# A change to a kernel

A Trainium2 kernel in raw Bass. Each change is traced through the code before it is run; then its result is given, and at the end why.

## The inputs

From the reference program:

~~~python
kernel_name = 'mk_seq_preln_d4_jaxref_r8_d32b67'
~~~

The reference program's inputs, by name, type and shape:

~~~text
L0_attn_hidden_states: float32 [2, 1024, 128]
L0_attn_w_attn: float32 [128, 384]
L0_attn_b_attn: float32 [384]
L0_attn_w_proj: float32 [128, 128]
L0_attn_b_proj: float32 [128]
L0_ffn_w_gate: int32 [384, 128]
L0_ffn_w_up: int32 [384, 128]
L0_ffn_w_down: int32 [128, 384]
L1_attn_Wq: float32 [128, 128]
L1_attn_bq: float32 [128]
L1_attn_Wk: float32 [128, 128]
L1_attn_bk: float32 [128]
L1_attn_Wv: float32 [128, 128]
L1_attn_bv: float32 [128]
L1_ffn_base_W: float32 [128, 128]
L1_ffn_base_b: float32 [128]
L1_ffn_shared_A: float32 [16, 128]
L1_ffn_shared_B: float32 [128, 16]
L1_ffn_routed_A: float32 [6, 16, 128]
L1_ffn_routed_B: float32 [6, 128, 16]
L1_ffn_router_W: float32 [6, 128]
L1_ffn_router_b: float32 [6]
L2_attn_Wq: float32 [128, 128]
L2_attn_bq: float32 [128]
L2_attn_Wk: float32 [128, 128]
L2_attn_bk: float32 [128]
L2_attn_Wv: float32 [128, 128]
L2_attn_bv: float32 [128]
L2_attn_Wo: float32 [128, 128]
L2_attn_bo: float32 [128]
L2_ffn_gate_w: float32 [128, 8]
L2_ffn_w1: float32 [8, 128, 256]
L2_ffn_b1: float32 [8, 256]
L2_ffn_w2: float32 [8, 256, 128]
L2_ffn_b2: float32 [8, 128]
L2_ffn_ln_g: float32 [8, 128]
L2_ffn_ln_b: float32 [8, 128]
L3_attn_W_qkv: float32 [128, 3072]
L3_attn_RF: float32 [16, 64, 64]
L3_attn_W_out: float32 [1024, 128]
L3_attn_b_out: float32 [128]
L3_ffn_gate_w: float32 [8, 128]
L3_ffn_w1: float32 [8, 512, 128]
L3_ffn_w2: float32 [8, 128, 512]
L3_ffn_w3: float32 [8, 512, 128]
~~~

## The kernel

This version passes the check below. Parts that the changes do not touch are left out, as marked.

~~~python
import collections
import itertools
from contextlib import ExitStack
import numpy as np
import concourse.bass as bass
from concourse import mybir
F32 = mybir.dt.float32
BF16 = mybir.dt.bfloat16
F32R = mybir.dt.float32r
I32 = mybir.dt.int32
ALU = mybir.AluOpType
ACT = mybir.ActivationFunctionType
AX = mybir.AxisListType
P = 128
B, S, D = 2, 1024, 128
T = B * S
NT = T // P
CH = 512
NC = T // CH
TPC = CH // P
# ... lines 21 to 28 stand in the diff
        self.nc, self.m, self.k, self.before, self.biased, self.counted = nc, m, k, before, biased, counted
# ... lines 30 to 36 stand in the diff
        return NC * self.biased + c + 1
    def split_xnT(self):
        self.split = tuple(self.m.rounded.take(name, [P, T], F32R) for name in ("x_high", "x_low"))
        self.m.splits += 1
        return self.split
    def split_value(self, c):
        return NC * self.splits_before + c + 1
    def loads(self, n):
        area = self.k % 2
        self.m.loads[area] += n
        return self.m.loaded[area], 16 * self.m.loads[area]
    def done(self, c):
        return NC * self.counted + c + 1
    def after(self, dve, c):
        self.statistics(dve, c)
        if c and self.early:
            self.normalise(dve, c - 1)
    def vector(self, dve):
        while self.counted_stats < NC:
            self.statistics(dve, self.counted_stats)
        while self.counted_xn < NC:
            self.normalise(dve, self.counted_xn)
    def statistics(self, dve, c):
        nc, m = self.nc, self.m
        assert c == self.counted_stats
        self.counted_stats += 1
        dve.wait_ge(*self.before.ready[c])
        for t in range(c * TPC, (c + 1) * TPC):
            last = nc.vector.bn_stats(m.stats[:, t, :], m.x[:, t, :])
        last.then_inc(m.ln_var, 1)
        dve.wait_ge(m.ln_var, 2 * self.value(c) - 1)
        for t in range(c * TPC, (c + 1) * TPC):
            last = nc.vector.bn_aggr(m.meanvar[:, t, :], m.stats[:, t, :])
        last.then_inc(m.ln_var, 1)
    def normalise(self, dve, c):
        nc, m = self.nc, self.m
        self.counted_xn += 1
        dve.wait_ge(m.ln_rstd, 2 * self.value(c))
        for t in range(c * TPC, (c + 1) * TPC):
            last = nc.vector.tensor_scalar(m.xn[:, t, :], m.x[:, t, :], m.meanvar[:, t, 0:1],
                                           m.rstd[:, t:t + 1], ALU.subtract, ALU.mult)
        last.then_inc(m.ln_xn, 1)
    def gpsimd(self, pool, bias):
# ... lines 80 to 91 stand in the diff
                high, low = self.split
                pool.wait_ge(m.x_high_set, self.split_value(c))
# ... lines 94 to 99 stand in the diff
            pool.wait_ge(m.consts_in, 16 * (2 + len(BIASES)))
        xs = m.x[:, c * TPC:(c + 1) * TPC, :]
        pool.wait_ge(m.ln_xn, self.value(c))
# ... lines 103 to 113 stand in the diff
            if n >= len(self.banks):
                pe.wait_ge(m.ln_xnT, self.value(n - len(self.banks)))
            for j in range(TPC):
                last = nc.tensor.transpose(m.ps[:, self.banks[n % len(self.banks)], j * P:(j + 1) * P], m.xn[:, n * TPC + j, :], m.ident[:, :])
            last.then_inc(m.ln_turned, 1)
            self.turned += 1
        pe.wait_ge(m.ln_xnT, self.value(c))
        if self.split:
            pe.wait_ge(m.x_low_set, self.split_value(c))
    def copy_xnT(self, act, c):
        nc, m = self.nc, self.m
        while self.copied < min(c + 1, NC):
            n = self.copied
            act.wait_ge(m.ln_turned, self.value(n))
            nc.scalar.activation(m.xnT[:, n * CH:(n + 1) * CH], m.ps[:, self.banks[n % len(self.banks)], :], ACT.Copy).then_inc(m.ln_xnT, 1)
            if self.split:
                act.wait_ge(m.ln_xnT, self.value(n))
                nc.scalar.activation(self.split[0][:, n * CH:(n + 1) * CH], m.xnT[:, n * CH:(n + 1) * CH], ACT.Copy).then_inc(m.x_high_set, 1)
            self.copied += 1
def l0_attn(nc, m, A, sem, sb, norm):
    H, HD, PAD, GH = 16, 8, 32, 4
    G = H // GH
    UNITS = B * G
    TB = S // P
# ... lines 138 to 155 left out
    before = sb("l0a_before", [P, 2, P], BF16)
# ... lines 157 to 193 left out
    def probs(g):
        i = g % RING
        return m.xnT[:, :].rearrange("p (h n) -> p h n", h=GH) if i == 0 else ring[:, i - 1, :, :]
# ... lines 197 to 205 left out
    def pieces_at():
        at = {}
        for u in range(1, UNITS):
# ... lines 209 to 212 left out
            for h, t in zip(range(first, end), span):
                gone += t
                while n < NP and (spent + cost[n] / 2) * sum(span) <= gone * sum(cost):
# ... lines 216 to 218 left out
            assert n == NP
# ... lines 220 to 261 left out
    BANK, FREED, EXPS = {}, {}, {}
# ... lines 263 to 288 left out
    def sync(sp):
# ... lines 290 to 295 left out
        sp.dma_start(before[:, :, :], A["L0_attn_before"]).then_inc(w_in, 16)
# ... lines 297 to 344 left out
    def gpsimd(pool):
        pool.wait_ge(w_in, w_all)
        nc.gpsimd.tensor_scalar(logw[:, :], weight[:, :], 1e-30, None, ALU.max).then_inc(log_steps, 1)
        pool.wait_ge(log_steps, 2)
        nc.gpsimd.tensor_scalar(logw[:, :], logw[:, :], 1 / SCALE, None, ALU.mult).then_inc(log_steps, 1)
        nc.gpsimd.tensor_scalar(masked[:, :], weight[:, :], 0.0, -1e30, ALU.is_le, ALU.mult).then_inc(log_steps, 1)
        pool.wait_ge(log_steps, 4)
        nc.gpsimd.tensor_tensor(logw[:, :], logw[:, :], masked[:, :], ALU.add).then_inc(log_steps, 1)
        pool.wait_ge(log_steps, 6)
        nc.gpsimd.tensor_tensor(log_low, logw[:, :], log_high.bitcast(F32), ALU.subtract).then_inc(log_steps, 1)
        for u in range(UNITS):
            for n in range(NG):
                for p in range(2):
                    if u * HALVES + 2 * n + p in BY_POOL:
                        weigh(pool, u, n, p)
    def tensor(pe):
        pe.wait_ge(w_in, w_all)
        for c in range(NC):
            norm.wait_xnT(pe, c)
            for j in range(2):
# ... lines 365 to 367 left out
                nc.tensor.matmul(m.ps[:, n % 4, :], w[:, j, :], m.xnT[:, c * CH:(c + 1) * CH], start=True, stop=True).then_inc(p_mm, 1)
            if c:
                pe.wait_ge(v_set, c)
            for t in range(c * TPC, (c + 1) * TPC):
                mm = nc.tensor.matmul(m.ps[:, 4, t % TPC * P:(t % TPC + 1) * P], m.xnT[:, t * P:(t + 1) * P], w[:, 2, :], start=True, stop=True)
# ... lines 373 to 380 left out
        def scores_by_query(u, n):
# ... lines 382 to 388 left out
            if kind == "diagonal":
                for e in range(2):
                    nc.tensor.matmul(m.ps[:, bank + e, :], identb[:, :], before[:, 0, :].unsqueeze(1).broadcast_to([P, TPC, P]),
                                     start=True, stop=False, skip_group_check=True)
                for i in range(TPC):
                    b = slice((at * TPC + i) * P, (at * TPC + i + 1) * P)
                    for e in range(2):
                        rows = slice(HALF * e, HALF * e + STACKED)
                        mm = nc.tensor.matmul(m.ps[:, bank + e, i * P:(i + 1) * P], qs[rows, u % BUFS, pair, b], ks[rows, u % BUFS, pair, b],
                                              start=False, stop=True, skip_group_check=True)
            else:
                wd = piece_width(n)
                for e in range(2):
                    rows = slice(HALF * e, HALF * e + STACKED)
# ... lines 403 to 411 left out
        def scores_by_key(u, at):
# ... lines 413 to 421 left out
            for e in range(2):
                rows = slice(HALF * e, HALF * e + LONG)
# ... lines 424 to 434 left out
            if with_mask:
                for e in range(2):
                    nc.tensor.matmul(m.ps[:, BANK[h, e], wd - P:wd], identb[:, :], before[:, 1, :], start=False, stop=True,
# ... lines 438 to 477 left out
    def scalar(act):
        def high(n):
            cs = slice(n // 2 % 2 * CH, (n // 2 % 2 + 1) * CH)
# ... lines 481 to 484 left out
            nc.scalar.activation(parts[:, 0, n % 2, cs], m.ps[:, n % 4, :], ACT.Identity, bias=bqk[:, n % 2:n % 2 + 1]).then_inc(high_set, 1)
        def mid(n):
            cs = slice(n // 2 % 2 * CH, (n // 2 % 2 + 1) * CH)
# ... lines 488 to 530 left out
    def vector(dve, after):
        def left_of_high(n):
            c = n // 2
            cs = slice(c % 2 * CH, (c % 2 + 1) * CH)
# ... lines 535 to 540 left out
        for n in range(2 * NC):
            c = n // 2
            cs = slice(c % 2 * CH, (c % 2 + 1) * CH)
# ... lines 544 to 554 left out
        dve.wait_ge(m.ln_xnT, norm.value(NC - 1))
        nc.vector.memset(m.ps[:, 7, :], 0.0).then_inc(cleared, 1)
        def maximum(u, n):
# ... lines 558 to 560 left out
            heads = slice(2 * pair, 2 * pair + 2)
# ... lines 562 to 584 left out
        def divide(u, qc):
# ... lines 586 to 588 left out
            turned = m.ps[:, BANK["turn_num", u, qc], :].rearrange("p (t h e) -> p t h e", h=GH, e=PAD)
            r = rec[:, k % 2, :].rearrange("p (t h) -> p t h", h=GH)
            nc.vector.reciprocal(r, turned[:, :, :, HD]).then_inc(rec_set, 1)
            dve.wait_ge(rec_set, k + 1)
            t0 = b * TB + qc * TPC
            nc.vector.tensor_tensor(o[:, t0:t0 + TPC, g * GH * HD:(g + 1) * GH * HD].rearrange("p t (h e) -> p t h e", e=HD),
                                    turned[:, :, :, 0:HD], r.unsqueeze(3).broadcast_to([P, TPC, GH, HD]), ALU.mult).then_inc(o_set, 1)
# ... lines 596 to 612 left out
    return Part([(x_done, norm.done(c)) for c in range(NC)], tensor=tensor, vector=vector, scalar=scalar, gpsimd=gpsimd, sync=sync,
                before_norm={"gpsimd": set_ones}, bias="L0_attn_b_proj")
def l0_ffn(nc, m, A, sem, sb, norm):
# ... lines 616 to 636 left out
    def tensor(pe):
        def gates(c):
            norm.wait_xnT(pe, c)
            cs = slice(c * CH, (c + 1) * CH)
# ... lines 641 to 683 left out
    return Part([(x_done, norm.done(c)) for c in range(NC)], tensor=tensor, vector=vector, scalar=scalar, sync=sync,
                before_norm={"scalar": widen})
def l1_attn(nc, m, A, sem, sb, norm):
# ... lines 687 to 695 left out
    bias = sb("l1a_bias", [P, 5, D])
# ... lines 697 to 708 left out
    def sync(sp):
# ... lines 710 to 714 left out
        sp.dma_start(bias[:, 0, :], A["L1_attn_bkv"][0:1, :].broadcast_to([P, D])).then_inc(w_in, 16)
        sp.dma_start(bias[:, 1, :], A["L1_attn_bkv"][1:2, :].broadcast_to([P, D])).then_inc(w_in, 16)
        sp.dma_start(bias[:, 4, :], A["L1_attn_bkv"][1:2, :].broadcast_to([P, D])).then_inc(w_in, 16)
# ... lines 718 to 729 left out
    def take_rotated(act):
        act.wait_ge(rot_mm, 1)
        nc.scalar.activation(w[:, 2:4, :].rearrange("p a b -> p (a b)"), m.ps[:, 0, 0:2 * P], ACT.Copy)
        nc.scalar.activation(bias[:, 2:4, :].rearrange("p a b -> p (a b)"), m.ps[:, 0, 2 * P:4 * P], ACT.Copy).then_inc(rot_set, 1)
    def tensor(pe):
        pe.wait_ge(rot_set, 1)
        for n, t in enumerate(ORDER):
# ... lines 737 to 741 left out
            nc.tensor.matmul(m.ps[:, n % 4, 0:width], m.xnT[:, t * P:(t + 1) * P], cols, start=True, stop=True).then_inc(mm_done, 1)
    def scalar(act):
        norm.copy_xnT(act, NC - 1)
        for half in range(2):
            act.wait_ge(step, STEPS * half + 4)
            nc.scalar.activation(ex[:, :, :], sc[:, :, :], ACT.Exp, scale=SCALE).then_inc(exps, 1)
    STEPS = 11
    def vector(dve, after):
        count = [0]
        def then(ins):
            ins.then_inc(step, 1)
            count[0] += 1
            dve.wait_ge(step, count[0])
        for n, t in enumerate(ORDER):
            dve.wait_ge(mm_done, n + 1)
            dst, k, b0 = (kv0[:, t, :, :], 2, 0) if t < HB else (qkv1[:, t - HB, :, :], 3, 2)
            nc.vector.tensor_tensor(dst, m.ps[:, n % 4, 0:k * D].rearrange("p (a d) -> p a d", d=D), bias[:, b0:b0 + k, :],
                                    ALU.add).then_inc(taken, 1)
        for half in range(2):
            dve.wait_ge(taken, 8 * half + 8)
            hs = slice(half * TPC, (half + 1) * TPC)
# ... lines 763 to 787 left out
            assert count[0] == STEPS * (half + 1)
        after(dve, 2)
        after(dve, 3)
    return Part([(x_done, 1), (x_done, 2), (step, STEPS), (step, 2 * STEPS)], tensor=tensor, vector=vector, scalar=scalar, sync=sync,
                before_norm={"vector": widen, "tensor": rotate, "scalar": take_rotated})
def l1_ffn(nc, m, A, sem, sb, norm):
    E, R = 6, 16
# ... lines 795 to 809 left out
    h_set, turned, hT_set = sem("l1f_h_set"), sem("l1f_turned"), sem("l1f_hT_set")
# ... lines 811 to 815 left out
    def tensor(pe):
        pe.wait_ge(w_in, w_all)
        for c in range(NC):
            norm.wait_xnT(pe, c)
            for j in range(TPC):
                t = c * TPC + j
                mm = nc.tensor.matmul(m.ps[:, c, j * W:(j + 1) * W], m.xnT[:, t * P:(t + 1) * P], wa[:, :], start=True, stop=True)
            mm.then_inc(h_mm, 1)
        norm.wait_xnT(pe, NC - 1)
        for c in range(NC + 1):
            if c < NC:
# ... lines 827 to 831 left out
                mm.then_inc(turned, 1)
            if c:
# ... lines 834 to 837 left out
                for j in range(TPC):
                    t = b * TPC + j
                    y = m.ps[:, 6 + b % 2, j * P:(j + 1) * P]
                    nc.tensor.matmul(y, m.xnT[:, t * P:(t + 1) * P], base[:, :], start=(j == 0), stop=False, skip_group_check=True)
                    mm = nc.tensor.matmul(y, hT[:, b % 2, j * P:(j + 1) * P], wb[:, :], start=False, stop=True, skip_group_check=True)
                mm.then_inc(y_mm, 1)
    def scalar(act):
# ... lines 845 to 847 left out
        for c in range(NC):
            act.wait_ge(turned, c + 1)
# ... lines 850 to 853 left out
    def vector(dve, after):
        count = [0]
        def then(ins):
            ins.then_inc(step, 1)
            count[0] += 1
            dve.wait_ge(step, count[0])
        L = r.logits
        then(nc.vector.memset(L[:, :, E:EP], -3e38))
        dve.wait_ge(w_in, w_all)
        hview = lambda c: m.ps[:, c, 0:TPC * W].rearrange("p (j w) -> p j w", w=W)
        for c in range(NC):
            dve.wait_ge(h_mm, c + 1)
            ts = slice(c * TPC, (c + 1) * TPC)
            nc.vector.tensor_copy(h[:, ts, E * R:HID], hview(c)[:, :, E * R:HID])
            ins = nc.vector.tensor_tensor(L[:, ts, 0:E], hview(c)[:, :, HID:W], rb[:, :].unsqueeze(1).broadcast_to([P, TPC, E]), ALU.add)
# ... lines 869 to 872 left out
        then(nc.vector.tensor_tensor(e_[:, :, :], L[:, :, :], bc(r.first[:, :]), ALU.subtract))
        then(nc.vector.tensor_tensor(sel_[:, :, :], r.is_first[:, :, :], r.is_second[:, :, :], ALU.add))
        assert STEP_D <= count[0], count[0]
# ... lines 876 to 884 left out
        for c in range(NC):
            ts = slice(c * TPC, (c + 1) * TPC)
# ... lines 887 to 898 left out
    return Part([(x_done, norm.done(c)) for c in range(NC)], tensor=tensor, vector=vector, scalar=scalar, sync=sync, bias="L1_ffn_base_b")
def l2_attn(nc, m, A, sem, sb, norm):
    H, HD = 16, 8
    G = H // 4
    PAD = 32
    TB = S // P
# ... lines 905 to 910 left out
    hmask = sb("l2a_hmask", [P, H])
    own = sb("l2a_own", [P, 4])
    early = sb("l2a_early", [P, NT * D])
    low, expd = (early[:, n * 2 * CH:(n + 1) * 2 * CH].rearrange("p (a b) -> p a b", a=2) for n in range(2))
    pos = sb("l2a_pos", [P, 2, CH])
    phi = sb("l2a_phi", [P, 2, T])
    ktok = sb("l2a_ktok", [P, NT, D])
    vpad = sb("l2a_vpad", [P, NT, H, PAD])
    qm = sb("l2a_qm", [P, 2, 4, P])
    at = sb("l2a_at", [P, 2, G, 4 * P])
    state = sb("l2a_state", [P, 2, H, PAD])
    numT = sb("l2a_numT", [P, 2, G * P])
    den, rec = sb("l2a_den", [P, 2, H]), sb("l2a_rec", [P, 2, H])
# ... lines 924 to 929 stand in the diff
    v_mm, v_set, k_turned, ktok_set = (sem(f"l2a_{n}") for n in ("v_mm", "v_set", "k_turned", "ktok_set"))
    qm_set, a_mm, a_set, s_mm, s_set = (sem(f"l2a_{n}") for n in ("qm_set", "a_mm", "a_set", "s_mm", "s_set"))
    n_mm, n_out, n_turned, den_set, rec_set, o_set = (sem(f"l2a_{n}") for n in ("n_mm", "n_out", "n_turned", "den_set", "rec_set", "o_set"))
    o_turned, oT_set, y_mm = (sem(f"l2a_{n}") for n in ("o_turned", "oT_set", "y_mm"))
    x_done = m.x_done
    def sync(sp):
        sp.dma_start(w[:, :, :], A["L2_attn_w"]).then_inc(w_in, 16)
        sp.dma_start(wo[:, :], A["L2_attn_wo"]).then_inc(w_in, 16)
        sp.dma_start(bqk[:, :], A["L2_attn_bqk"]).then_inc(w_in, 16)
        sp.dma_start(bv[:, :], A["L2_attn_bv"].broadcast_to([P, D])).then_inc(w_in, 16)
        sp.dma_start(causal[:, :], A["causal"]).then_inc(w_in, 16)
        sp.dma_start(hmask[:, :], A["hmask"]).then_inc(w_in, 16)
    def clear(pool):
        pool.wait_ge(w_in, w_all)
        nc.gpsimd.memset(vpad[:, :, :, :], 0.0).then_inc(zeroed, 1)
# ... lines 945 to 951 stand in the diff
            pool.wait_ge(phi_set, 2 * c + 1)
            if t >= 2:
                pool.wait_ge(a_mm, G * (t - 1))
            nc.gpsimd.tensor_tensor(qm[:, t % 2, :, :], phi[:, 0, t * P:(t + 1) * P].unsqueeze(1).broadcast_to([P, 4, P]),
# ... lines 956 to 961 stand in the diff
            norm.wait_xnT(pe, c)
            cs = slice(c * CH, (c + 1) * CH)
            for j in range(2):
                n = 2 * c + j
                if n >= 4:
                    pe.wait_ge(phi_set, n - 3)
                nc.tensor.matmul(m.ps[:, n % 4, :], w[:, j, :], m.xnT[:, cs], start=True, stop=True).then_inc(p_mm, 1)
            if c:
                pe.wait_ge(v_set, c)
            for t in range(c * TPC, (c + 1) * TPC):
                mm = nc.tensor.matmul(m.ps[:, 4, t % TPC * P:(t % TPC + 1) * P], m.xnT[:, t * P:(t + 1) * P], w[:, 2, :], start=True, stop=True)
            mm.then_inc(v_mm, 1)
        for c in range(NC):
# ... lines 975 to 983 left out
        def scores(t):
            pe.wait_ge(qm_set, t + 1)
            for g in range(G):
                if t:
                    pe.wait_ge(a_set, G * (t - 1) + g + 1)
                rows = slice(PAD * g, PAD * (g + 1))
# ... lines 990 to 1040 left out
    def scalar(act):
        for n in range(2 * NC):
# ... lines 1043 to 1047 left out
            nc.scalar.activation(pos[:, n % 2, :], m.ps[:, n % 4, :], ACT.Relu, bias=bqk[:, n % 2:n % 2 + 1]).then_inc(expd_set, 1)
# ... lines 1049 to 1062 left out
    def vector(dve, after):
# ... lines 1064 to 1071 left out
        for n in range(2 * NC):
            if n + 1 < 2 * NC:
                lower(n + 1)
            if n % 2:
# ... lines 1076 to 1078 left out
                ts = slice(c * TPC, (c + 1) * TPC)
                nc.vector.tensor_tensor(vpad[:, ts, :, 0:HD], m.ps[:, 4, :].rearrange("p (t h e) -> p t h e", h=H, e=HD),
# ... lines 1081 to 1099 left out
        def divide(t):
            dve.wait_ge(n_turned, t + 1)
            turned = m.ps[:, 5, :].rearrange("p (h e) -> p h e", e=PAD)
            nc.vector.tensor_scalar(den[:, t % 2, :], turned[:, :, HD], 1e-6, None, ALU.add).then_inc(den_set, 1)
# ... lines 1104 to 1106 left out
            nc.vector.tensor_tensor(o[:, t, :].rearrange("p (h e) -> p h e", e=HD), turned[:, :, 0:HD],
                                    rec[:, t % 2, :].unsqueeze(2).broadcast_to([P, H, HD]), ALU.mult).then_inc(o_set, 1)
        def add(c):
            dve.wait_ge(y_mm, c + 1)
            dve.wait_ge(m.biased, norm.biased_value(c))
            xs = m.x[:, c * TPC:(c + 1) * TPC, :]
            nc.vector.tensor_tensor(xs, m.ps[:, 6, :].rearrange("p (j d) -> p j d", d=D), xs, ALU.add).then_inc(x_done, 1)
            after(dve, c)
        for t in range(NT + 2):
            if t < NT:
                mask_scores(t)
            if t < NT:
                mask_state(t)
            if t >= 2:
                divide(t - 2)
            if t >= TPC + 3 and (t - 3) % TPC == 0:
# ... lines 1123 to 1135 stand in the diff
    w1_high, w1_low = (m.rounded.take(f"l2f_w1_{n}", [P, 2, F], F32R) for n in ("high", "low"))
    w2c = sb("l2f_w2c", [P, 2, FT, D])
    w2_mean = sb("l2f_w2_mean", [P, 2, FT])
    b1 = sb("l2f_b1", [P, E, FT])
    gate = sb("l2f_gate", [P, E])
    lnb = sb("l2f_lnb", [E, D])
    lng = sb("l2f_lng", [P, E, D])
    b2, b2_high, b2_low = (sb(f"l2f_b2{n}", [2 * E, D]) for n in ("", "_high", "_low"))
    b2_rows = m.rounded.take("l2f_b2_rows", [P, D], F32R)
    b2_mean, is_high, is_low = (sb(f"l2f_{n}", [2 * E, 1]) for n in ("b2_mean", "is_high", "is_low"))
    pick = m.rounded.take("l2f_pick", [P, E, P], F32R)
    hT = sb("l2f_hT", [P, 2, FT, CH])
    z = sb("l2f_z", [P, 3, TPC, D])
    square = sb("l2f_square", [P, TPC, D])
# ... lines 1150 to 1158 left out
    wte_set, turned, wteT_set, lnb_mm, lnb_added = (sem(f"l2f_{n}") for n in ("wte_set", "turned", "wteT_set", "lnb_mm", "lnb_added"))
# ... lines 1160 to 1162 left out
    def sync(sp):
        sp.dma_start(gate[:, :], A["L2_ffn_gate_w"]).then_inc(small_in, 16)
# ... lines 1165 to 1175 left out
    def tensor(pe):
        pe.wait_ge(small_in, small_all)
        for t in range(NT):
            if t % TPC == 0:
                norm.wait_xnT(pe, t // TPC)
            mm = nc.tensor.matmul(m.ps[:, 5, t * E:(t + 1) * E], m.xnT[:, t * P:(t + 1) * P], gate[:, :], start=True, stop=True)
        mm.then_inc(logits, 1)
        def up(n):
            e, c = divmod(n, NC)
            cs = slice(c * CH, (c + 1) * CH)
# ... lines 1186 to 1189 left out
            for f in range(FT):
                fs = slice(f * P, (f + 1) * P)
# ... lines 1192 to 1212 left out
        def turn_weights():
            pe.wait_ge(wte_set, 1)
            for c in range(NC):
# ... lines 1216 to 1219 left out
                mm.then_inc(turned, 1)
# ... lines 1221 to 1229 left out
        for n in range(STEPS):
# ... lines 1231 to 1237 left out
        down(STEPS - 1)
    def scalar(act):
# ... lines 1240 to 1256 left out
        def turn(c):
            act.wait_ge(turned, c + 1)
            nc.scalar.activation(wteT[:, c * CH:(c + 1) * CH], m.ps[0:E, 6 + c % 2, :], ACT.Copy).then_inc(wteT_set, 1)
        for n in range(STEPS):
            e, c = divmod(n, NC)
            for f in range(FT):
                act.wait_ge(up_done, FT * n + f + 1)
                if n >= 2:
                    act.wait_ge(o_done, n - 1)
                nc.scalar.activation(hT[:, n % 2, f, :], m.ps[:, 2 * (n % 2) + f, :], ACT.Gelu, bias=b1[:, e, f:f + 1]).then_inc(h_done, 1)
            if n == 1:
                act.wait_ge(step, 2 + RANK_STEPS)
                nc.scalar.activation(gap[:, :], gap[:, :], ACT.Exp).then_inc(exps, 1)
            if n == 4:
                for k in range(NC):
                    turn(k)
            if c == 0 and e + 1 < E:
                round_weights(e + 1)
# ... lines 1275 to 1281 stand in the diff
                pool.wait_ge(up_done, FT * NC * (e - 1))
            nc.gpsimd.tensor_tensor(w1_low[:, e % 2, :], w[:, e % 2, W1:W1 + F], w1_high[:, e % 2, :].bitcast(F32), ALU.subtract).then_inc(w1_low_set, 1)
            pool.wait_ge(w2_summed, 2 * e + 2)
            if e >= 2:
                pool.wait_ge(o_done, NC * (e - 1))
            for f in range(FT):
                ins = nc.gpsimd.tensor_scalar(w2c[:, e % 2, f, :], w[:, e % 2, W2 + f * D:W2 + (f + 1) * D], w2_mean[:, e % 2, f:f + 1], None, ALU.subtract)
            ins.then_inc(w2_centred, 1)
        split_weights(0)
        for n in range(STEPS):
            e, c = divmod(n, NC)
            if c == 0 and e + 1 < E:
                split_weights(e + 1)
            if n >= 4:
                pool.wait_ge(y_set, n - 3)
            pool.wait_ge(squared, n + 1)
            nc.gpsimd.tensor_scalar(ve[:, n % 4, :], ss[:, n % 4, :], 1.0 / D, EPS, ALU.mult, ALU.add).then_inc(scales, 1)
            pool.wait_ge(scales, 3 * n + 1)
            nc.gpsimd.tensor_tensor(rs[:, n % 4, :], ve[:, n % 4, :], m.power[:, 0:TPC], ALU.pow).then_inc(scales, 1)
            pool.wait_ge(scales, 3 * n + 2)
# ... lines 1302 to 1307 stand in the diff
            ins.then_inc(step, 1)
            count[0] += 1
            dve.wait_ge(step, count[0])
        def sum_weights(e):
            dve.wait_ge(w_in[e % 2], 16 * (e // 2 + 1))
            if e >= 2:
                dve.wait_ge(w2_centred, e - 1)
            nc.vector.tensor_reduce(w2_mean[:, e % 2, :], w[:, e % 2, W2:W2 + F].rearrange("p (f d) -> p f d", d=D), AX.X, ALU.add).then_inc(w2_summed, 1)
            dve.wait_ge(w2_summed, 2 * e + 1)
            nc.vector.tensor_scalar(w2_mean[:, e % 2, :], w2_mean[:, e % 2, :], 1.0 / D, None, ALU.mult).then_inc(w2_summed, 1)
        def bias_rows():
            dve.wait_ge(small_in, small_all)
            I = m.ident
# ... lines 1321 to 1340 left out
        L = r.logits
        dve.wait_ge(logits, 1)
        then(nc.vector.tensor_copy(L[:, :, :].rearrange("p t e -> p (t e)"), m.ps[:, 5, 0:NT * E]))
# ... lines 1344 to 1346 left out
        assert count[0] == 2 + RANK_STEPS
# ... lines 1348 to 1378 left out
        for n in range(STEPS):
# ... lines 1380 to 1382 left out
                weights()
            if n >= 2:
                add(n - 2)
                if n - 2 >= STEPS - NC:
                    after(dve, n - 2 - (STEPS - NC))
            if n == 5:
                dve.wait_ge(y_done, n - 1)
                for k in range(NC):
                    add_biases(k)
                dve.wait_ge(lnb_added, NC)
            if c == 0 and e + 1 < E:
                sum_weights(e + 1)
        for n in (STEPS - 2, STEPS - 1):
# ... lines 1396 to 1402 stand in the diff
    TB = S // P
    SW = D + 1
    sb("rounded", [P, ROUNDED])
    m.rounded.fresh()
    x_high, x_low = norm.split_xnT()
    wrf_high, wrf_low = (m.rounded.take(n, [P, 2 * RT, P], F32R) for n in ("wrf_high", "wrf_low"))
    wqk = sb("l3a_wqk", [P, 2 * RT, D])
    rf = sb("l3a_rf", [P, RT, P])
    wv = sb("l3a_wv", [P, RT, P])
    wout = sb("l3a_wout", [P, RT, D])
    rows = sb("l3a_rows", [P, 2])
    sel = m.rounded.take("l3a_sel", [P, RT, P], F32R)
    rn = m.rounded.take("l3a_rn", [P, 2, CH], F32R)
# ... lines 1416 to 1426 left out
    norm.banks = (7,)
# ... lines 1428 to 1454 left out
    def before_norm(pe):
# ... lines 1456 to 1613 left out
    def vector(dve, after):
# ... lines 1615 to 1621 left out
        def reciprocals(c, step):
# ... lines 1623 to 1626 left out
            elif step <= 4:
# ... lines 1628 to 1631 left out
            elif step == 5:
# ... lines 1633 to 1635 left out
            elif step == 6:
# ... lines 1637 to 1662 left out
    return Part([(x_done, norm.done(c)) for c in range(NC)], tensor=tensor, vector=vector, scalar=scalar_main, sync=sync,
                before_norm={"tensor": before_norm, "scalar": scalar, "vector": low_products}, bias="L3_attn_b_out")
def l3_ffn(nc, m, w_dram, gate_dram, sem, sb, sb_late, norm):
    E, F = 8, 512
# ... lines 1667 to 1675 left out
    gate = sb("l3f_gate", [P, E])
# ... lines 1677 to 1718 left out
    turned, xgT_set, up_done, sg_done, h_done, down_done, y_set = (m.again() for _ in range(7))
    back_in = [m.again() for _ in range(NC)]
    y_done = sem("l3f_y_done")
    def sync(sp):
        sp.dma_start(gate[:, :], gate_dram).then_inc(gate_in, 16)
# ... lines 1724 to 1726 left out
        for c in range(NC):
            sp.wait_ge(m.ln_xn, norm.value(c))
# ... lines 1729 to 1738 left out
        for c in range(NC):
            for half in range(2):
                ts = slice(half * NT + c * TPC, half * NT + (c + 1) * TPC)
                sp.dma_start(back[:, ts, :], rows[:, ts, :]).then_inc(back_in[c].sem, 16)
# ... lines 1743 to 1754 left out
    def gpsimd(pool):
        def gather(s):
            if s >= RING:
                pool.wait_ge(*turned(s - RING + 1))
            nc.gpsimd.indirect_dma_start(xg[:, s % RING, :], None, m.token_rows, bass.IndirectOffsetOnAxis(ap=token_i[:, s:s + 1], axis=0),
                                         ).then_inc(gathered[s % RING], 16)
        constants(pool)
        pool.wait_ge(*rows_out(16 * NC))
        pool.wait_ge(*listed(1))
        for s in range(RING):
            gather(s)
        pool.wait_ge(*listed(2))
        for s in range(TILES):
            if s + RING < TILES:
                gather(s + RING)
            pool.wait_ge(*y_set(s + 1))
            nc.gpsimd.indirect_dma_start(m.expert_rows, bass.IndirectOffsetOnAxis(ap=target_i[:, s:s + 1], axis=0), y[:, s % RING, :], None,
                                         ).then_inc(scattered[s % RING], 16)
    def tensor(pe):
        pe.wait_ge(gate_in, gate_all)
# ... lines 1775 to 1781 stand in the diff
        nc.tensor.matmul(m.ps[:, 3, 0:E], ones[:, :], chosen_sum[:, :], start=True, stop=True).then_inc(counted.sem, 1)
        ranks = m.ps[:, 4, 0:NX * E]
        nc.tensor.matmul(ranks, earlier[:, :], chosen[:, :, :].rearrange("p t e -> p (t e)"), start=True, stop=False, skip_group_check=True)
        for t in range(NX - 1):
            mm = nc.tensor.matmul(ranks[:, (t + 1) * E:NX * E], ones[:, :], chosen[:, t, :].unsqueeze(1).broadcast_to([P, NX - 1 - t, E]),
                                  start=False, stop=(t == NX - 2), skip_group_check=True)
        mm.then_inc(counted.sem, 1)
        for t in range(NX):
            pe.wait_ge(*found(t // TB + 1))
            mm = nc.tensor.matmul(m.ps[:, 2, 0:2 * TILES], at_place[:, t, :], source[:, t, :, :].rearrange("p n s -> p (n s)"),
                                  start=(t == 0), stop=(t == NX - 1))
        mm.then_inc(mapped.sem, 1)
        def turn(s):
# ... lines 1795 to 1797 left out
            nc.tensor.transpose(m.ps[:, 6 + s % 2, 0:P], xg[:, s % RING, :], m.ident[:, :]).then_inc(turned.sem, 1)
# ... lines 1799 to 1841 left out
                act.wait_ge(*shifted(1))
                nc.scalar.activation(e1[:, :, :], d1[:, :, :], ACT.Exp, scale=-1.0).then_inc(exps.sem, 1)
                act.wait_ge(*shifted(2))
                nc.scalar.activation(e2[:, :, :], d2[:, :, :], ACT.Exp, scale=-1.0).then_inc(exps.sem, 1)
            act.wait_ge(*down_done(s + 1))
            if s >= RING:
                act.wait_ge(scattered[s % RING], 16 * (s // RING))
            nc.scalar.activation(y[:, s % RING, :], m.ps[:, 4 + s % 2, 0:D], ACT.Copy).then_inc(y_set.sem, 1)
    TB = NX // 4
    def vector(dve, after):
        n = [0]
        def then(ins):
            ins.then_inc(step, 1)
            n[0] += 1
# ... lines 1856 to 1862 stand in the diff
            then(nc.vector.tensor_tensor(d2[:, :, :], bc(r.second[:, :]), L[:, :, :], ALU.subtract))
            nc.vector.tensor_scalar(d2[:, :, :], d2[:, :, :], 0.0, None, ALU.max).then_inc(shifted.sem, 1)
        def masks():
            then(nc.vector.scalar_tensor_tensor(out=fac[:, :, :], in0=L[:, :, :], scalar=-1.0, in1=L[:, :, :], op0=ALU.mult, op1=ALU.max))
            then(nc.vector.tensor_tensor(keep1[:, :, :], fac[:, :, :], bc(r.first[:, :]), ALU.max))
            then(nc.vector.tensor_tensor(keep2[:, :, :], fac[:, :, :], bc(r.second[:, :]), ALU.max))
            dve.wait_ge(*shifted(2))
            then(nc.vector.scalar_tensor_tensor(out=keep1[:, :, :], in0=keep1[:, :, :], scalar=0.02, in1=d1[:, :, :], op0=ALU.mult, op1=ALU.is_ge))
            then(nc.vector.scalar_tensor_tensor(out=keep2[:, :, :], in0=keep2[:, :, :], scalar=0.02, in1=d2[:, :, :], op0=ALU.mult, op1=ALU.is_ge))
            then(nc.vector.tensor_tensor(keep2[:, :, :], keep2[:, :, :], r.is_first[:, :, :], ALU.is_gt))
        def weights():
            dve.wait_ge(*exps(2))
            then(nc.vector.tensor_tensor(keep1[:, :, :], keep1[:, :, :], e1[:, :, :], ALU.mult))
            then(nc.vector.tensor_tensor(keep2[:, :, :], keep2[:, :, :], e2[:, :, :], ALU.mult))
# ... lines 1877 to 1880 left out
        def places():
# ... lines 1882 to 1912 left out
            for q in range(4):
                ts = slice(q * TB, (q + 1) * TB)
                nc.vector.tensor_tensor(at_place[:, ts, :], place[:, ts].unsqueeze(2).broadcast_to([P, TB, P]),
# ... lines 1916 to 1938 left out
        def copy_turned(s):
            dve.wait_ge(*turned(s + 1))
# ... lines 1941 to 1981 left out
def largest(nc, then, m, r, E, values, value, chosen):
    bc = lambda a: a[:, :].unsqueeze(2).broadcast_to([P, NT, E])
    early_wins = m.descending[:, 0:E].unsqueeze(1).broadcast_to([P, NT, E])
    then(nc.vector.tensor_reduce(value[:, :], values[:, :, :], AX.X, ALU.max))
    then(nc.vector.tensor_tensor(r.tmp[:, :, :], values[:, :, :], bc(value), ALU.is_equal))
# ... lines 1987 to 1991 left out
    then(nc.vector.scalar_tensor_tensor(out=r.rest[:, :, :], in0=r.is_first[:, :, :], scalar=-3e38, in1=r.logits[:, :, :], op0=ALU.mult, op1=ALU.add))
# ... lines 1993 to 1997 left out
BIASES = ["L0_attn_b_proj", "L1_ffn_base_b", "L2_attn_bo", "L3_attn_b_out"]
# ... lines 1999 to 2007 left out
class Arena:
# ... lines 2009 to 2013 left out
    def take(self, name, shape, dt=F32):
        size = {F32: 4, F32R: 4, I32: 4, BF16: 2}[dt]
        words = (int(np.prod(shape[1:])) * size + 31) // 32 * 8
        assert self.used + words <= self.area.shape[1], (name, self.used, words)
# ... lines 2018 to 2024 left out
def program(nc, A, out, parts):
    with ExitStack() as ctx:
# ... lines 2027 to 2031 left out
        m.ps = ctx.enter_context(nc.psum_tensor("ps", [P, 8, 512], F32))
# ... lines 2033 to 2037 left out
        m.xnT = sb("xnT", [P, T])
# ... lines 2039 to 2041 left out
        m.meanvar = sb("meanvar", [P, NT, 2])
        m.vareps = sb("vareps", [P, NT])
        m.rstd = sb("rstd", [P, NT])
        m.power = sb("power", [P, NT])
        m.bias = sb("bias", [P, len(BIASES), D])
        m.consts_in, m.x_in, m.set_up, m.out_written = sem("consts_in"), [sem(f"x_in{c}") for c in range(NC)], sem("set_up"), sem("out_written")
        m.ln_var, m.ln_rstd = sem("ln_var"), sem("ln_rstd")
# ... lines 2049 to 2056 left out
        m.bias_of = {name: m.bias[:, n, :] for n, name in enumerate(BIASES)}
# ... lines 2058 to 2063 left out
        for k, name in enumerate(parts):
            sb = arenas[k % 2].fresh()
            norm = Norm(nc, m, k, built[-1][1] if built else start, sum(p.bias is not None for _, p in built),
                        sum(p.ready[0][0] is m.x_done for _, p in built))
# ... lines 2068 to 2071 left out
            if name == "l1_attn":
                part = l1_attn(nc, m, A, sem, sb, norm)
            if name == "l1_ffn":
                part = l1_ffn(nc, m, A, sem, sb, norm)
            if name == "l2_attn":
                part = l2_attn(nc, m, A, sem, sb, norm)
            if name == "l2_ffn":
                part = l2_ffn(nc, m, A, sem, sb, norm)
            if name == "l3_attn":
                part = l3_attn(nc, m, A, sem, sb, norm)
            if name == "l3_ffn":
                late = arenas[0].fresh()
                late("rounded", [P, ROUNDED])
                part = l3_ffn(nc, m, A["L3_ffn_w"], A["L3_ffn_gate_w"], sem, sb, late, norm)
# ... lines 2086 to 2091 stand in the diff
        @block.sync
        def _(sp):
            x_view = A["x"].rearrange("(t p) d -> p t d", p=P)
            for c in range(NC):
                sp.dma_start(m.x[:, c * TPC:(c + 1) * TPC, :], x_view[:, c * TPC:(c + 1) * TPC, :]).then_inc(m.x_in[c], 16)
            sp.dma_start(m.ident[:, :], A["ident"]).then_inc(m.consts_in, 16)
            sp.dma_start(m.descending[:, :], A["descending"]).then_inc(m.consts_in, 16)
            for n, name in enumerate(BIASES):
                m_bias = m.bias[:, n, :]
                sp.dma_start(m_bias, A[name].broadcast_to([P, D])).then_inc(m.consts_in, 16)
            for k, (norm, part) in enumerate(built):
                if k >= 2:
                    for c in range(NC):
                        sp.wait_ge(*built[k - 2][1].ready[c])
# ... lines 2106 to 2108 left out
            for c in range(NC):
                sp.wait_ge(*last.ready[c])
# ... lines 2111 to 2113 left out
        def _(pe):
            for norm, part in built:
                if "tensor" in part.before_norm:
                    part.before_norm["tensor"](pe)
# ... lines 2118 to 2120 left out
        def _(dve):
            for norm, part in built:
                if "vector" in part.before_norm:
                    part.before_norm["vector"](dve)
                norm.vector(dve)
                part.vector(dve, after(norm))
        @block.scalar
        def _(act):
            for norm, part in built:
                if "scalar" in part.before_norm:
                    part.before_norm["scalar"](act)
                part.scalar(act)
        @block.gpsimd
        def _(pool):
            nc.gpsimd.memset(m.xn1[:, :, D:D + 1], 1.0).then_inc(m.set_up, 1)
            nc.gpsimd.memset(m.power[:, :], -0.5).then_inc(m.set_up, 1)
            for norm, part in built:
# ... lines 2138 to 2144 stand in the diff
    c = np.ascontiguousarray
    f = {}
    f["x"] = c(a["L0_attn_hidden_states"]).reshape(T, D)
    f["ident"] = np.eye(P, dtype=np.float32)
    f["descending"] = c(np.broadcast_to(np.arange(8, 0, -1, dtype=np.float32), (P, 8)))
    up = lambda w: np.asarray(w).transpose(0, 2, 1)
    down = lambda w: np.asarray(w).transpose(0, 2, 1).reshape(w.shape[0], -1, P, D).transpose(0, 2, 1, 3).reshape(w.shape[0], P, -1)
    f["L3_ffn_w"] = c(np.concatenate([up(a["L3_ffn_w1"]), up(a["L3_ffn_w3"]), down(a["L3_ffn_w2"])], axis=2))
    f["L3_ffn_gate_w"] = c(np.asarray(a["L3_ffn_gate_w"]).T)
    w = np.asarray(a["L0_attn_w_attn"])
    mix = lambda a: a.reshape(*a.shape[:-1], 16, 8).swapaxes(-1, -2).reshape(a.shape)
    w = w.reshape(D, 3, D)
    f["L0_attn_w"] = c(np.concatenate([mix(w[:, :2]), w[:, 2:]], axis=1))
# ... lines 2158 to 2164 left out
    before = np.where(np.tril(np.ones((P, P)), -1) > 0, -1e30, 0)
    f["L0_attn_before"] = c(np.stack([before, before.T], axis=1)).astype(bf16)
# ... lines 2167 to 2175 left out
    theta = (np.float32(1) / (np.power(np.float32(10000.0), np.arange(0, 8, 2, dtype=np.float32)) / np.float32(8))).astype(np.float32)
# ... lines 2177 to 2218 left out
    for name in BIASES:
# ... lines 2220 to 2232 left out
~~~

## The check

Each version is built for the chip and then run in the instruction-level simulator with its race detector on. The run must end, and the outputs must be finite and agree with the reference within bounds. A version can fail by a data race, a semaphore race, a deadlock, NaN or inf, wrong values, a read of memory that it has not written, or a refusal by the build. The simulator fills memory that was never written with NaN and refuses most reads of bytes that still belong to an earlier tile. The race detector takes semaphore waits and drains, with what follows from them, as order. Queue order serves between TensorE's matmuls and transposes, except in the row-tile case below; on another engine it does not order a compute instruction's write after an earlier compute instruction's read, whatever the distance. It also counts as data races, when nothing orders them, two engines on one PSUM bank and 32-partition quadrant, reads included; two matmuls from different row tiles of one tiling mode into one bank and quadrant; and two Pool instructions in which different Q7 cores both read or both write the same 16 partitions, the cores being counted from each operand's start partition. A wait on an engine's compute instruction covers its earlier compute instructions. Most reads of SBUF or PSUM bytes last written under another tensor's name are refused, padding included.

## Change 1, to the kernel above

~~~diff
--- before.py
+++ after.py
@@ -21,8 +21,8 @@
 LN_EPS = 1e-5
 class Part:
     def __init__(self, ready, tensor=None, vector=None, scalar=None, gpsimd=None, sync=None,
-                 before_norm=None, bias=None, early=True):
-        self.ready, self.before_norm, self.bias, self.early = ready, before_norm or {}, bias, early
+                 before_norm=None, bias=None, early=True, roots=False):
+        self.ready, self.before_norm, self.bias, self.early, self.roots = ready, before_norm or {}, bias, early, roots
         self.tensor, self.vector, self.scalar, self.gpsimd, self.sync = tensor, vector, scalar, gpsimd, sync
 class Norm:
     def __init__(self, nc, m, k, before, biased, counted):
@@ -30,7 +30,7 @@
         self.early = before.early
         self.banks, self.bias_late = (6, 7), False
         self.split, self.splits_before = None, m.splits
-        self.counted_stats = self.counted_xn = self.turned = self.copied = 0
+        self.counted_stats = self.counted_roots = self.counted_xn = self.turned = self.copied = 0
     def value(self, c):
         return NC * self.k + c + 1
     def biased_value(self, c):
@@ -80,12 +80,8 @@
         nc, m = self.nc, self.m
         if self.k == 0:
             pool.wait_ge(m.set_up, 2)
-        for c in range(NC):
-            ts = slice(c * TPC, (c + 1) * TPC)
-            pool.wait_ge(m.ln_var, 2 * self.value(c))
-            nc.gpsimd.tensor_scalar(m.vareps[:, ts], m.meanvar[:, ts, 1], LN_EPS, None, ALU.add).then_inc(m.ln_rstd, 1)
-            pool.wait_ge(m.ln_rstd, 2 * self.value(c) - 1)
-            nc.gpsimd.tensor_tensor(m.rstd[:, ts], m.vareps[:, ts], m.power[:, ts], ALU.pow).then_inc(m.ln_rstd, 1)
+        while self.counted_roots < NC:
+            self.root(pool, self.counted_roots)
         for c in range(NC):
             if self.split:
                 cs = slice(c * CH, (c + 1) * CH)
@@ -94,6 +90,15 @@
                 nc.gpsimd.tensor_tensor(low[:, cs], m.xnT[:, cs], high[:, cs].bitcast(F32), ALU.subtract).then_inc(m.x_low_set, 1)
             if bias is not None and not self.bias_late:
                 self.add_bias(pool, bias, c)
+    def root(self, pool, c):
+        nc, m = self.nc, self.m
+        assert c == self.counted_roots
+        self.counted_roots += 1
+        ts = slice(c * TPC, (c + 1) * TPC)
+        pool.wait_ge(m.ln_var, 2 * self.value(c))
+        nc.gpsimd.tensor_scalar(m.vareps[:, ts], m.meanvar[:, ts, 1], LN_EPS, None, ALU.add).then_inc(m.ln_rstd, 1)
+        pool.wait_ge(m.ln_rstd, 2 * self.value(c) - 1)
+        nc.gpsimd.tensor_tensor(m.rstd[:, ts], m.vareps[:, ts], m.power[:, ts], ALU.pow).then_inc(m.ln_rstd, 1)
     def add_bias(self, pool, bias, c):
         nc, m = self.nc, self.m
         if c == 0 and self.k == 0:
@@ -103,11 +108,9 @@
         nc.gpsimd.tensor_tensor(xs, xs, bias.unsqueeze(1).broadcast_to([P, TPC, D]), ALU.add).then_inc(m.biased, 1)
     def wait_xnT(self, pe, c):
         nc, m = self.nc, self.m
-        if self.turned == 0:
-            pe.wait_ge(*self.before.ready[NC - 1])
-            if self.k == 0:
-                pe.wait_ge(m.set_up, 2)
-                pe.wait_ge(m.consts_in, 16 * (2 + len(BIASES)))
+        if self.turned == 0 and self.k == 0:
+            pe.wait_ge(m.set_up, 2)
+            pe.wait_ge(m.consts_in, 16 * (2 + len(BIASES)))
         while self.turned < min(c + 2, NC):
             n = self.turned
             pe.wait_ge(m.ln_xn, self.value(n))
@@ -924,6 +927,7 @@
     o = early.rearrange("p (t d) -> p t d", d=D)
     oT = sb("l2a_oT", [P, CH])
     norm.bias_late = True
+    norm.banks = (5, 6)
     w_in, w_all = norm.loads(6)
     zeroed, own_set = sem("l2a_zeroed"), sem("l2a_own_set")
     p_mm, lowered, expd_set, elu_set, phi_set = (sem(f"l2a_{n}") for n in ("p_mm", "lowered", "expd_set", "elu_set", "phi_set"))
@@ -945,7 +949,7 @@
         nc.gpsimd.memset(state[:, :, :, :], 0.0).then_inc(zeroed, 1)
         pool.wait_ge(zeroed, 2)
         nc.gpsimd.memset(vpad[:, :, :, HD:VW], 1.0).then_inc(zeroed, 1)
-    def gpsimd(pool):
+    def gpsimd(pool, root):
         pool.wait_ge(own_set, 1)
         for t in range(NT):
             c = t // TPC
@@ -956,6 +960,8 @@
                                     own[:, :].unsqueeze(2).broadcast_to([P, 4, P]), ALU.mult).then_inc(qm_set, 1)
             if 1 <= t <= NC:
                 norm.add_bias(pool, m.bias_of["L2_attn_bo"], t - 1)
+            if t >= 2 * TPC and t % TPC == 1:
+                root(pool, t // TPC - 2)
     def tensor(pe):
         pe.wait_ge(w_in, w_all)
         for c in range(NC):
@@ -1123,13 +1129,14 @@
                 add((t - 3) // TPC - 1)
         add(NC - 1)
     return Part([(x_done, norm.done(c)) for c in range(NC)], tensor=tensor, vector=vector, scalar=scalar, gpsimd=gpsimd, sync=sync,
-                before_norm={"gpsimd": clear}, bias="L2_attn_bo", early=False)
+                before_norm={"gpsimd": clear}, bias="L2_attn_bo", roots=True)
 def l2_ffn(nc, m, A, sem, sb, norm):
     E, F = 8, 256
     FT = F // P
     W1, W2, B1 = 0, F, 2 * F
     EPS = 1e-6
     STEPS = E * NC
+    norm.banks = (7, 3)
     m.rounded.fresh()
     x_high, x_low = norm.split_xnT()
     w = sb("l2f_w", [P, 2, 2 * F])
@@ -1275,7 +1282,7 @@
             if n:
                 squares(n - 1)
         squares(STEPS - 1)
-    def gpsimd(pool):
+    def gpsimd(pool, root):
         def split_weights(e):
             pool.wait_ge(w1_high_set, e + 1)
             if e >= 2:
@@ -1302,6 +1309,8 @@
             if n == 0:
                 pool.wait_ge(wte_set, 1)
             nc.gpsimd.tensor_tensor(wrs[:, n % 4, :], rs[:, n % 4, :], wte[:, c * TPC:(c + 1) * TPC, e], ALU.mult).then_inc(scales, 1)
+            if n > STEPS - NC + 1:
+                root(pool, n - (STEPS - NC + 2))
     def vector(dve, after):
         count = [0]
         def then(ins):
@@ -1396,7 +1405,7 @@
             add(n)
             after(dve, n - (STEPS - NC))
     return Part([(y_done, STEPS - NC + c + 1) for c in range(NC)], tensor=tensor, vector=vector, scalar=scalar, gpsimd=gpsimd, sync=sync,
-                early=False)
+                early=False, roots=True)
 def l3_attn(nc, m, A, sem, sb, norm):
     HEADS, DH, R = 16, 64, 64
     RT = HEADS * R // P
@@ -1775,7 +1784,7 @@
         for t in range(NT):
             if t % TPC == 0:
                 norm.wait_xnT(pe, t // TPC)
-            last = nc.tensor.matmul(m.ps[:, 5, t * E:(t + 1) * E], m.xnT[:, t * P:(t + 1) * P], gate[:, :], start=True, stop=True)
+            last = nc.tensor.matmul(m.ps[:, 0, t * E:(t + 1) * E], m.xnT[:, t * P:(t + 1) * P], gate[:, :], start=True, stop=True)
         last.then_inc(logits.sem, 1)
         pe.wait_ge(*consts_set(8))
         pe.wait_ge(*marked(3))
@@ -1856,7 +1865,7 @@
             dve.wait_ge(step, n[0])
         dve.wait_ge(*logits(1))
         L = r.logits
-        then(nc.vector.tensor_copy(L[:, :, :].rearrange("p t e -> p (t e)"), m.ps[:, 5, 0:NT * E]))
+        then(nc.vector.tensor_copy(L[:, :, :].rearrange("p t e -> p (t e)"), m.ps[:, 0, 0:NT * E]))
         bc = lambda a: a.unsqueeze(2).broadcast_to([P, NT, E])
         def distances():
             nc.vector.tensor_tensor(d1[:, :, :], bc(r.first[:, :]), L[:, :, :], ALU.subtract).then_inc(shifted.sem, 1)
@@ -2086,6 +2095,8 @@
             built.append((norm, part))
         last = built[-1][1]
         following = {id(a): b for (a, _), (b, _) in zip(built, built[1:])}
+        def root(norm):
+            return following[id(norm)].root if id(norm) in following else lambda pool, c: None
         def after(norm):
             return following[id(norm)].after if id(norm) in following else lambda dve, c: None
         block = ctx.enter_context(nc.Block())
@@ -2138,7 +2149,9 @@
                 if "gpsimd" in part.before_norm:
                     part.before_norm["gpsimd"](pool)
                 norm.gpsimd(pool, m.bias_of.get(part.bias))
-                if part.gpsimd:
+                if part.gpsimd and part.roots:
+                    part.gpsimd(pool, root(norm))
+                elif part.gpsimd:
                     part.gpsimd(pool)
 ALL_PARTS = ["l0_attn", "l0_ffn", "l1_attn", "l1_ffn", "l2_attn", "l2_ffn", "l3_attn", "l3_ffn"]
 def layouts(a):
~~~

### Trace

1. The hunks in order.
- `Part` gains `roots`; `Norm` gains `counted_roots`.
- `Norm.gpsimd`: the root loop becomes `while self.counted_roots < NC: self.root(...)`. `root` has the same two Pool instructions, on `vareps`, `rstd`, `ln_var`, `ln_rstd`.
- `wait_xnT` loses `pe.wait_ge(*self.before.ready[NC - 1])`; the `k == 0` waits stay.
- l2_attn: `norm.banks = (5, 6)`, a Pool `root` call at some t, `early=False` dropped, `roots=True`.
- l2_ffn: `norm.banks = (7, 3)`, a Pool `root` call at late n, `roots=True`, `early=False` kept.
- l3_ffn: gate logits move from bank 5 to bank 0, for both write and read.
- `program`: a `root(norm)` helper, and a dispatch on `part.roots`.

2. Does `root` keep its semaphore values? `ln_var` reaches 2·value(c) after `bn_aggr` of chunk c. `ln_rstd` rises by 2 per chunk, in order c = 0..3, by the assert. The add waits for `2*value(c)`, and the pow for `2*value(c)-1`. `counted_roots` belongs to the next part's Norm, and that part's `norm.gpsimd` continues from there. Total 8 per part, as before. The counting closes.

3. Pool in l2_attn: `t >= 8 and t % 4 == 1` gives t = 9 and 13, so c = 0 and 1. On DVE, `add(c)` then `after(dve, c)` runs at t = 7, 11, 15 (`t >= 7`, `(t-3)%4==0`), so `add(0)`, `add(1)`, `add(2)`, and then `add(3)` after the loop. Does Pool block DVE in a cycle? At Pool t = 9, after qm(9), root(0) waits for statistics(0), which follow DVE iteration 7. DVE iteration 7 needs masks to t = 7, `divide(5)` and y_mm 1. These need qm up to about 8 or 9 if TensorE runs ahead in program order; Pool has issued qm(9) before root(0).

4. Exactly: does y_mm 1 need qm(10)? `scores(t)` waits for `qm_set t+1`. y for chunk 0 covers tiles 0..3, whose divides end at DVE iteration 5 (`divide(3)`). The TensorE main loop is left out, but DVE consumes y_mm 1 at iteration 7, before `mask_scores(8)`. DVE provides `a_set` through tile 7 by then, and `scores(t)` waits `a_set G*(t-1)+g+1`; so `scores(9)` needs mask 8, which DVE does only after `add(0)`. y(0) therefore precedes scores(9) in any passing order. qm(9) is issued before root(0), so no cycle arises. For root(1) at t = 13, y_mm 2 at DVE iteration 11 likewise precedes scores(13); qm(13) is already issued.

5. `add(c)` also waits for `biased_value(c)`, given by Pool `add_bias` at t = 1..4, long before t = 9.

6. With `early` now true, `after(dve, c)` also normalises c - 1 for c ≥ 1, and normalise waits for `ln_rstd 2*value(c)`. At DVE t = 11: `add(1)`, statistics(1), normalise(0), which waits for root(0), issued by Pool at t = 9 after qm(9). Pool's qm(9) needs `a_mm G*8`: scores of tile 7, which need masks of tile 6. Satisfied. At t = 15: normalise(1) waits for root(1), at Pool t = 13 after qm(13), which needs scores(11), so masks to 10; DVE has done 15. root(1) needs statistics(1), from DVE iteration 11. Satisfied.

7. After the loop: `add(3)`, statistics(3), normalise(2), waiting for root(2). Pool finishes t = 14, 15, then goes to the next part, l2_ffn. No `before_norm` is passed on the visible l2_ffn lines, as its Return reads `gpsimd=gpsimd, sync=sync, early=False, roots=True`. `norm.gpsimd` then runs root(2), whose statistics(2) came at t = 15, then root(3), whose statistics(3) come before normalise(2) in `after`. Does root(2) stand behind anything blocked? qm(15) needs scores(13); all masks are done. No cycle. The `while` in `norm.vector` then finishes normalise(3).

8. Where does normalise write, and who still reads it? `m.xn` is shared. In l2_attn, xn is read by that part's own transposes, finished before its scores. DVE normalise(0) of l2_ffn writes `m.xn` tiles 0..3 after these reads: DVE has passed waits on y_mm, a later TensorE instruction, and a wait covers the engine's earlier ones. Ordered. `meanvar` and `stats` were already rewritten by the earlier statistics. `rstd` chunk 0 is overwritten by root(0) on Pool; its readers are the old normalise on DVE, before `bn_aggr` whose `ln_var` Pool awaits. Ordered.

9. x: normalise reads x of chunk c - 1 while nothing else writes it until the next `add_bias` or the part's own adds on DVE. In l2_ffn bias is None by its Return. Closed.

10. Now the removed TensorE wait. `before.ready[NC-1]` guaranteed every earlier part's work was over before transposes wrote `m.ps` banks. Now `n = 0` waits only for `ln_xn value(0)`, and n = 1 for `value(1)`. `wait_xnT` sits on TensorE, after all the previous part's TensorE instructions, so TensorE writes are in queue order. The danger is another engine still reading or writing the target bank.

11. Take l2_attn with banks (5, 6), previous l1_ffn. There y uses banks `6 + b % 2`, b = 0..3; chunk 2 is read from bank 6 by DVE, chunk 3 from bank 7. Transpose n = 1 goes to bank 6 after `ln_xn value(1)`. l1_ffn is early: normalise(1) sits in `after(dve, 2)`, presumably called after the add of chunk 2, so bank 6's last read precedes it on DVE, and its semaphore covers earlier DVE instructions. Bank 5 in l1_ffn: `turned`/hT would have to sit in banks 4 and 5 (h uses 0..3), read by ScalarE; hT_set then gates y, so the last y implies those reads. But TensorE itself waited hT_set before its last y, in its own queue. Ordered. The default (6, 7) would have put n = 1 in bank 7, still being read for chunk 3, which explains the change.

12. l2_attn's own use: projections in banks n % 4, v in bank 4. Transposes in 5, 6 do not meet them. Banks 5 and 6 are later written by the main loop, and the last xnT copy there was awaited by TensorE in `wait_xnT(pe, 3)`. Closed.

13. l2_ffn, banks (7, 3), previous l2_attn: bank 5 is turned (`divide`), bank 6 is y, read by `add`. Banks 7 and 3 may hold scores, state or numerators; the lines are left out. Transpose 0 waits for `ln_xn value(0)`, signalled at DVE iteration 11, but TensorE reaches it after its whole l2_attn program, whose final y needs oT, from divide(15), from numerators copied out. So every scores, state and numerator consumer of the last tile was awaited through the chain, except a state read or mask not needed after tile 15. `mask_state(15)` precedes divide(15) on DVE, whose o_set covers it. ScalarE's copies precede oT copies in ScalarE's queue. Only `add(3)` on bank 6 can remain, and 6 is avoided.

14. l2_ffn internally: logits in bank 5 are written by the gate matmul. Bank 5's last reader was divide(15), chained as above. Up banks are `2*(n%2)+f`, 0..3; transpose 3 lands in bank 3, copied out before `wait_xnT(…,3)` passes. `turn_weights` uses 6 + c % 2, much later. Whether `bias_rows` or others touch bank 6 early is hidden; any DVE write would follow add(3).

15. l3_attn has banks (7,), previous l2_ffn. Its last reads: up banks 0..3; turned 6, 7 read long earlier. O banks likely 4, 5 and 6, 7: `o_done` into z. TensorE `before_norm` of l3_attn already ran ahead of `wait_xnT` there without this wait. Transpose 0 waits for normalise(0), which for `early=False` runs in `norm.vector`, after `add(31)` and all statistics. So `ln_xn value(0)` implies every DVE l2_ffn access. For ScalarE, squares(31) feeds Pool scales, which feed add(31). Ordered.

16. Pool in l2_ffn: `n > 29` gives n = 30, 31, roots c = 0, 1. `after(dve, 0)` statistics happen in `add(28)`, at DVE n = 30: `weights…; if n >= 2: add(28)`. Root(0) at Pool n = 30, after scales(30). Does add(28) need Pool scales of 31? It needs wrs(28). `y_set n-3` and ring depth 4 permit it. Root(1) needs statistics(1), after add(29) at DVE n = 31, using wrs(29). DVE n = 31 may need Pool's scales for 29 only, already issued before root(0); scales(31) comes after root(0), which needs only DVE n = 30. No cycle: at DVE n = 30 nothing visible needs Pool's n = 31. Roots 2 and 3 come in l3_attn's `norm.gpsimd` after the loop.

17. Is l3_ffn fed by l3_attn with default banks (6, 7)? Its readiness is `x_done` and early. n = 0 to bank 6, n = 1 to bank 7; l3_attn's own uses are left out. Moving logits from bank 5 to 0 suggests that l3_attn's final output read is in bank 5, or 4 and 5. The gate matmul for t = 0 follows `wait_xnT(0)`, which waits for `ln_xn` only up to `value(1)`; chunk 3's last add could be reading. Bank 0 was presumably drained. The reader and writer both moved, so `m.ps[:, 0, 0:NT * E]` matches. Is bank 0 used elsewhere in l3_ffn? Counted 3, ranks 4, mapped 2, turns 6 and 7, y 4 + s % 2; up banks probably 0..3, after `source` depends on the ranking, which follows the logits copy on DVE. Ordered.

18. Other parts: l0_ffn after l0_attn, banks (6, 7). l0_attn's DVE memset of bank 7 is early. Its final output banks are hidden. l1_attn after l0_ffn, likewise hidden. l1_ffn after l1_attn: DVE finishes reading PSUM (`taken`) long before `after(dve, 2)`; l1_attn projections use banks 0..3, and l1_ffn h goes to banks 0.. after normalise. ORDER's last `taken` precedes the later half's steps. `after(dve, 2)` and `(3)` come at the end. Closed.

19. ScalarE `copy_xnT` writes `m.xnT` chunk n after `ln_turned`, which covers all TensorE reads by the previous part. But l0_attn's `probs` uses `m.xnT` as a ring, written by ScalarE and perhaps weighed by Pool; TensorE reads them last, so they are covered.

20. Weighing: all traced cycles and banks close where printed. The riskiest access is the transposes of a new part beginning while the previous part's last chunks are still being added. The reassigned banks (5, 6), (7, 3) and logits in 0 match precisely the banks under those last reads; the closing line is `pe.wait_ge(m.ln_xn, self.value(n))`. Residual risk lies in the hidden final banks of l0_attn, l0_ffn and l3_attn. The forecast is a pass.

Verdict before the run: it passes the check (chance of passing: 73 in 100).

### Result

The version passed the check. It also gave the right result on a Trainium2 chip.

## Why change 1 passed

A near version deadlocked:

~~~text
DeadlockException: Deadlock detected!
simulate(): machine quiescent with 37 timeline(s) still parked — deadlock:
  core 0 I-10126: parked on SemWait { wait: SyncWait { sync_type: semaphore, id: 108, ant_name: Some("ln_rstd"), wait_mode: sem_ge_imm, wait_value: Some(42), wait_reg: None }, receive_overhead_ns: 7 }
  core 0 I-12633: parked on SemWait { wait: SyncWait { sync_type: semaphore, id: 191, ant_name: Some("l2a_n_mm"), wait_mode: sem_ge_imm, wait_value: Some(13), wait_reg: None }, receive_overhead_ns: 4 }
[cut]
~~~

From that version to this one:

~~~diff
--- before.py
+++ after.py
@@ -950,5 +950,5 @@
         pool.wait_ge(zeroed, 2)
         nc.gpsimd.memset(vpad[:, :, :, HD:VW], 1.0).then_inc(zeroed, 1)
-    def gpsimd(pool):
+    def gpsimd(pool, root):
         pool.wait_ge(own_set, 1)
         for t in range(NT):
@@ -961,4 +961,6 @@
             if 1 <= t <= NC:
                 norm.add_bias(pool, m.bias_of["L2_attn_bo"], t - 1)
+            if t >= 2 * TPC and t % TPC == 1:
+                root(pool, t // TPC - 2)
     def tensor(pe):
         pe.wait_ge(w_in, w_all)
@@ -1128,5 +1130,5 @@
         add(NC - 1)
     return Part([(x_done, norm.done(c)) for c in range(NC)], tensor=tensor, vector=vector, scalar=scalar, gpsimd=gpsimd, sync=sync,
-                before_norm={"gpsimd": clear}, bias="L2_attn_bo")
+                before_norm={"gpsimd": clear}, bias="L2_attn_bo", roots=True)
 def l2_ffn(nc, m, A, sem, sb, norm):
     E, F = 8, 256
@@ -1783,5 +1785,5 @@
             if t % TPC == 0:
                 norm.wait_xnT(pe, t // TPC)
-            last = nc.tensor.matmul(m.ps[:, 5, t * E:(t + 1) * E], m.xnT[:, t * P:(t + 1) * P], gate[:, :], start=True, stop=True)
+            last = nc.tensor.matmul(m.ps[:, 0, t * E:(t + 1) * E], m.xnT[:, t * P:(t + 1) * P], gate[:, :], start=True, stop=True)
         last.then_inc(logits.sem, 1)
         pe.wait_ge(*consts_set(8))
@@ -1864,5 +1866,5 @@
         dve.wait_ge(*logits(1))
         L = r.logits
-        then(nc.vector.tensor_copy(L[:, :, :].rearrange("p t e -> p (t e)"), m.ps[:, 5, 0:NT * E]))
+        then(nc.vector.tensor_copy(L[:, :, :].rearrange("p t e -> p (t e)"), m.ps[:, 0, 0:NT * E]))
         bc = lambda a: a.unsqueeze(2).broadcast_to([P, NT, E])
         def distances():
~~~

The easiest place to break it is l2_attn, where the new version drops `early=False`. Its DVE loop then calls `after(dve, c)`, which runs `self.normalise(dve, c - 1)`, and that waits for `ln_rstd` at `2 * self.value(c)`. For l2_ffn (k = 5) chunk 0 this is 2·21 = 42, the value in the message.

DVE meets that wait at t = 11, inside `add(1)`. In the near version Pool's l2_attn had no `root`, so the root of l2_ffn's chunk 0 came only in `norm.gpsimd`, after all 16 tiles. By the code, DVE has masked tile 11 and stops. `scores(13)` then lacks `a_set` for tile 12, and Pool's tile 15 waits for `a_mm` at G·14, so Pool never reaches the root. The parked `l2a_n_mm` wait for 13 is likely the numerator of tile 12 stuck behind this; its engine is not named.

`if t >= 2 * TPC and t % TPC == 1: root(pool, t // TPC - 2)` issues chunk 0's root at t = 9 and chunk 1's at t = 13. Pool reaches t = 9 needing only scores up to tile 7, and `statistics(0)` is done at DVE t = 7. `normalise(1)` at t = 15 finds `root(1)` issued likewise. That circular semaphore wait, read from the code and the message, decides the case.

The trace in hindsight. The forecast was right. Steps 3, 4, 6 and 7 decided it: they place the roots at t = 9 and 13 against the early normalises at t = 11 and 15, and the near run confirms that chunk 0's root is needed inside that loop.

Step 20 is false where the new banks "match precisely the banks under those last reads": l2_attn's (5, 6) avoids bank 7, the last l1_ffn read, and l2_ffn's (7, 3) avoids bank 6, read by `add(3)`. It also ranks the banks as riskiest, while the run shown failed on the root.

Steps 11, 13, 14, 15, 17, 18 and 19 rest partly on left-out lines or guesses. The pass settles those doubts for the simulator, and the chip gave the right result. Whether bank 5 in l3_ffn would have raced is not run.

To carry over. When a part's early normalise is moved into the previous part's DVE loop, check that the Pool instruction which feeds its wait is issued before any Pool wait that depends on DVE going past that normalise.
